# A change to a kernel

A Trainium2 kernel in raw Bass. Each change is traced through the code before it is run; then its result is given, and at the end why.

## The inputs

The reference program's inputs, by name, type and shape:

~~~text
L0_attn_x: float32 [2, 2048, 128]
L0_attn_Wq: float32 [8, 128, 128]
L0_attn_bq: float32 [8, 128]
L0_attn_Wk: float32 [8, 128, 128]
L0_attn_bk: float32 [8, 128]
L0_attn_Wv: float32 [8, 128, 128]
L0_attn_bv: float32 [8, 128]
L0_attn_Wo: float32 [8, 128, 128]
L0_attn_bo: float32 [8, 128]
L0_attn_ln1_s: float32 [8, 128]
L0_attn_ln1_b: float32 [8, 128]
L0_attn_Wf1: float32 [8, 128, 512]
L0_attn_bf1: float32 [8, 512]
L0_attn_Wf2: float32 [8, 512, 128]
L0_attn_bf2: float32 [8, 128]
L0_attn_ln2_s: float32 [8, 128]
L0_attn_ln2_b: float32 [8, 128]
L0_ffn_Wr: float32 [128, 8]
L0_ffn_W1: float32 [8, 128, 512]
L0_ffn_b1: float32 [8, 512]
L0_ffn_W2: float32 [8, 512, 128]
L0_ffn_b2: float32 [8, 128]
~~~

## The kernel

This version passes the check below. Parts that the changes do not touch are left out, as marked.

~~~python
import concourse.bass as bass
from concourse import mybir
from contextlib import ExitStack
L, D, F, E = 8, 128, 512, 8
T, P = 4096, 128
SEQ_TILES = 4
TS = 512
TILES = T // TS
STEPS = L * TILES
TT = T // P
MT = TT + E - 1
MTP = MT + 1
FC = F // P
EPS_LN, EPS_IN, EPS_Z = 1e-6, 1e-5, 1e-6
CQ, CK, CV, CF1 = 0, D, 2 * D, 3 * D
SCOLS = 3 * D + F
CO, CF2, CP = 0, D, D + F
BQ, BK, BV, BO, S1C, B1C, BF2, S2C, B2C, BF1 = range(10)
WCOLS = CP + 9 + FC
PAIRS = MTP // 2
MCOLS = 2 * F + FC
def build(nc, x, spack, wpack, wr, mpack, b2, out):
    f32, f32r, bf16, i32, u32 = mybir.dt.float32, mybir.dt.float32r, mybir.dt.bfloat16, mybir.dt.int32, mybir.dt.uint32
    ALU, ACT, AX = mybir.AluOpType, mybir.ActivationFunctionType, mybir.AxisListType
    ctx = ExitStack()
    with ctx:
        def sb(name, shape, dt=f32):
            return ctx.enter_context(nc.sbuf_tensor(name, shape, dt))
        def sem(name):
            return ctx.enter_context(nc.semaphore(name))
        xs = nc.dram_tensor("moe_in", (MTP * P, D), f32, kind="Internal").ap()
        ys = nc.dram_tensor("moe_out", (MTP * P, D), f32, kind="Internal").ap()
        x0 = sb("x0", [P, TT, D])
        xT = sb("xT", [P, T])
        w = sb("w", [P, 2, WCOLS])
        wst = sb("wst", [P, SCOLS])
        wh = sb("wh", [P, 2, SCOLS], f32r)
        wl = sb("wl", [P, 2, SCOLS], f32r)
        xh = sb("xh", [P, TS], f32r)
        xl = sb("xl", [P, TS], f32r)
        x1h = sb("x1h", [P, TS], f32r)
        x1l = sb("x1l", [P, TS], f32r)
        ident = sb("ident", [P, P])
        nil = sb("nil", [P, SCOLS])
        qz = sb("qz", [P, TILES, TS])
        mq = sb("mq", [P, 4, TS])
        kvz = sb("kvz", [P, 8, TS])
        kz, vz = kvz[:, 0:4, :], kvz[:, 4:8, :]
        xg = kvz[:, :, :].rearrange("p (t a) (b d) -> p (t a b) d", a=1, d=D)
# ... lines 50 to 56 stand in the diff
        x1 = sb("x1", [P, 2, TS])
        st = sb("st", [P, 2, 4, 6])
        ag = sb("ag", [P, 2, 4, 2])
        ve = sb("ve", [P, 2, 4])
        rstd = sb("rstd", [P, 2, 4])
        mhalf = sb("mhalf", [P, TT])
        kp = sb("kp", [P, TILES])
        kvp = sb("kvp", [P, TILES])
        ks = sb("ks", [P, 2, 6])
        nwo = sb("nwo", [P, 2, D])
# ... lines 67 to 72 left out
        wrs = sb("wrs", [P, E])
        rmx = sb("rmx", [P, TT])
        rd = sb("rd", [P, TT, E])
        re = sb("re", [P, TT, E])
        cand = sb("cand", [P, TT, E])
        cmx = sb("cmx", [P, TT])
        oh = sb("oh", [P, TT, E])
        ohb = sb("ohb", [P, TT, E], bf16)
        w8 = sb("w8", [P, E])
        psm = sb("psm", [P, TT])
        pmax = sb("pmax", [P, TT])
        tri = sb("tri", [P, P], bf16)
        onesb = sb("onesb", [P, P], bf16)
        tot = sb("tot", [P, TT, E])
        cum = sb("cum", [P, TT, E])
        onest = sb("onest", [P, TT])
        ntf = sb("ntf", [P, 4, E])
        nti = sb("nti", [P, 2, E], i32)
        slf = sb("slf", [P, TT])
        slot = sb("slot", [P, TT], u32)
        tix = sb("tix", [1, MTP])
        exf = sb("exf", [1, MTP])
        exi = sb("exi", [1, MTP], i32)
        ones_r = sb("ones_r", [1, P])
        wm = sb("wm", [P, 2, MCOLS])
        b2r = sb("b2r", [1, 2, D])
        mx = sb("mx", [P, 2, D])
        mxT = sb("mxT", [P, 2, D])
        mh = sb("mh", [P, 2, FC, P])
        my = sb("my", [P, 2, D])
        res = qz[:, 0:4, :].rearrange("p g (a d) -> p g a d", d=D)
        zero = nil[:, 0:TS]
        B = [ctx.enter_context(nc.psum_tensor(f"bank{i}", [P, TS], f32)) for i in range(8)]
        QKV, OB, O2, TOK, HB = B[0:2], B[2], B[3], B[4:6], B[6:8]
        in_x, in_w, in_r = [sem(f"in_x{i}") for i in range(4)], [sem(f"in_w{i}") for i in range(2)], sem("in_r")
        in_s, wh_d, wl_d, xh_d, xl_d, x1h_d, x1l_d = (sem(n) for n in ("in_s", "wh_d", "wl_d", "xh_d", "xl_d", "x1h_d", "x1l_d"))
        consts = sem("consts")
# ... lines 110 to 119 stand in the diff
        o_mm, o_gelu, h_mm, h_gelu, f2_mm, f2_gelu = (sem(n) for n in ("o_mm", "o_gelu", "h_mm", "h_gelu", "f2_mm", "f2_gelu"))
        y_d, tok_d, bn_d, ag_d, ve_d, rs_d, nrm_d, feat_d, xo_d = ([sem(f"{n}{i}") for i in (1, 2)] for n in
            ("y_d", "tok_d", "bn_d", "ag_d", "ve_d", "rs_d", "nrm_d", "feat_d", "xo_d"))
# ... lines 123 to 133 stand in the diff
            for j in range(LOOP.stop, STEPS + 2):
                step(j, lambda k: 0)
# ... lines 136 to 147 stand in the diff
        def lay(i):
            return i // TILES % 2
        def vec(i, c):
            return w[:, lay(i), CP + c:CP + c + 1]
        def seq(i):
            return i // SEQ_TILES % 2
        def nseq(i, n):
            return n(0.25) + i // SEQ_TILES + 1
        def wait_input(eng, a, n):
            if a >= TILES:
                eng.wait_ge(xo_d[1], n(1) + a - TILES + 1)
            else:
                eng.wait_ge(xT_d, a + 1)
            if a >= 1:
                eng.wait_ge(qkv_mm, n(3) + 3 * a)
        @block.sync
        def _(eng):
# ... lines 165 to 167 left out
            eng.dma_start(wrs[:, :], wr).then_inc(in_r, 16)
            eng.dma_start(wst[:, :], spack[0, :, :]).then_inc(in_s, 16)
# ... lines 170 to 172 left out
            xz = xs.rearrange("(p a) d -> p (a d)", p=P)
            for c in range(MTP * D // TS):
                eng.dma_start(xz[:, c * TS:(c + 1) * TS], zero).then_inc(zeroed, 16)
            def split_weights(m):
                eng.wait_ge(wl_d, m)
                eng.dma_start(wst[:, :], spack[bass.ds(m, 1), :, :].rearrange("l p c -> p (l c)")).then_inc(in_s, 16)
            def load_experts(row):
                for i in range(2):
                    ex = eng.value_load(exi[0:1, bass.ds(row + i, 1)], min_val=0, max_val=E - 1)
                    eng.dma_start(wm[:, i, :], mpack[bass.ds(ex, 1), :, :].rearrange("e p c -> p (e c)")).then_inc(m_w[i], 16)
# ... lines 183 to 191 stand in the diff
                if (j + 7) % TILES == 0 and (j + 7) // TILES < L:
                    m = (j + 7) // TILES
                    if m >= 2:
                        eng.wait_ge(xo_d[1], n(1) + j - 1)
# ... lines 196 to 206 stand in the diff
                eng.wait_ge(fin_r2, 4 * (g + 1))
                eng.dma_start(ov[g], res[:, g % 4, :, :]).then_inc(fin_st[g % 4], 16)
            for g in range(4):
                eng.wait_ge(fin_st[g], 16 * TILES // 4)
        @block.gpsimd
        def _(eng):
            eng.memset(nil[:, :], 0.0).then_inc(consts, 1)
            eng.memset(ident[:, :], 0.0).then_inc(consts, 1)
            eng.memset(mhalf[:, :], -0.5).then_inc(consts, 1)
            eng.memset(epst[:, :], EPS_LN).then_inc(consts, 1)
            eng.memset(one[:, :], 1.0).then_inc(consts, 1)
            eng.memset(onesb[:, :], 1.0).then_inc(consts, 1)
            eng.memset(onest[:, :], 1.0).then_inc(consts, 1)
            eng.memset(ones_r[:, :], 1.0).then_inc(consts, 1)
            eng.iota(w8[:, :], [[-1, E]], base=E, channel_multiplier=0, allow_small_or_imprecise_dtypes=True).then_inc(consts, 1)
            eng.iota(tix[:, :], [[1, MTP]], base=0, channel_multiplier=0, allow_small_or_imprecise_dtypes=True).then_inc(consts, 1)
            eng.wait_ge(consts, 10)
            eng.affine_select(out=ident[:, :], in_=ident[:, :], compare_op=ALU.not_equal, fill=1.0,
# ... lines 225 to 249 stand in the diff
                    norm_root(j - 2, 1, n)
                if ok(j):
                    norm_root(j, 0, n)
                if ok(a):
                    eng.wait_ge(xh_d, n(1) + a + 1)
                    eng.tensor_tensor(out=xl[:, :], in0=xT[:, tile_of(a)], in1=xh[:, :].bitcast(f32), op=ALU.subtract).then_inc(xl_d, 1)
                if ok(j):
                    eng.wait_ge(x1h_d, n(1) + j + 1)
# ... lines 258 to 282 stand in the diff
                    last.then_inc(m_h, 1)
                nc.scalar.preload_act_table_set("gelu_apprx_tanh_and_others")
            def step(j, n):
# ... lines 286 to 291 stand in the diff
                        eng.activation(hb[:, f, :], HB[f % 2][:, :], ACT.Gelu_apprx_tanh, bias=vec(j - 1, BF1 + f)).then_inc(h_gelu, 1)
                if ok(j - 2) and j % 2 == 0:
                    eng.wait_ge(feat_d[1], n(1) + j - 1)
                    eng.activation(xT[:, tile_of(j - 2)], OB[:, :], ACT.Identity, scale=vec(j - 2, S2C), bias=vec(j - 2, B2C)).then_inc(xo_d[1], 1)
                if ok(j + 6) and j % 2 == 0:
                    wait_input(eng, j + 6, n)
                    eng.activation(xh[:, :], xT[:, tile_of(j + 6)], ACT.Copy).then_inc(xh_d, 1)
                if j % 2:
                    window(j, n)
                if pair(j) is not None:
                    expert_gelus(pair(j), n)
# ... lines 303 to 311 left out
                if ok(a):
                    if a >= 4:
                        eng.wait_ge(KV_d, n(1) + a - 3)
                        eng.wait_ge(Q_d, n(1) + a - 3)
                    for c, (dst, b) in enumerate(((kz[:, a % 4, :], BK), (qz[:, a % TILES, :], BQ), (vz[:, a % 4, :], BV))):
                        if j % 2 == 0 or c == 2:
                            eng.wait_ge(qkv_mm, n(3) + 3 * a + c + 1)
                            if c == 2:
                                eng.wait_ge(qkv_ev, n(3) + 3 * a + 2)
                            eng.activation(dst, QKV[(3 * a + c) % 2][:, :], ACT.Identity, bias=vec(a, b)).then_inc(qkv_ev, 1)
            def window(j, n):
                ap = [a for a in (j + 4, j + 5) if ok(a)]
# ... lines 324 to 337 stand in the diff
                for g in sp:
                    eng.wait_ge(ln_d, n(1) + g + 1)
                    eng.activation(sz[:, g % 4, :], sz[:, g % 4, :], ACT.Exp, scale=-1.0).then_inc(s_d, 1)
                if ap or sp:
                    nc.scalar.preload_act_table_set("gelu_apprx_tanh_and_others")
            steps(eng, step)
        @block.vector
        def _(eng):
# ... lines 346 to 348 left out
            for t in range(TT):
                eng.wait_ge(st0_d, TT)
                last = eng.bn_aggr(ag0[:, t, :], st0[:, t, :])
            last.then_inc(ag0_d, 1)
            eng.wait_ge(rs0_d, 1)
            for t in range(TT):
                eng.tensor_scalar(xn[:, t, :], x0[:, t, :], ag0[:, t, 0:1], rs0[:, 1, t:t + 1],
                                  ALU.subtract, ALU.mult).then_inc(xn_d, 1)
            chain = [0]
            def link(ins):
                chain[0] += 1
# ... lines 360 to 401 stand in the diff
                    eng.tensor_tensor(out=ybuf[:, 0, :], in0=OB[:, :], in1=xT[:, tile_of(g)], op=ALU.add).then_inc(y_d[0], 1)
                else:
                    eng.wait_ge(f2_gelu, n(1) + g + 1)
                    eng.tensor_tensor(out=ybuf[:, 1, :], in0=O2[:, :], in1=x1[:, g % 2, :], op=ALU.add).then_inc(y_d[1], 1)
            def statistics(g, i, n):
                eng.wait_ge(tok_d[i], n(1) + g + 1)
                for c in range(4):
                    last = eng.bn_stats(st[:, i, c, :], TOK[i][:, c * P:(c + 1) * P])
                last.then_inc(bn_d[i], 1)
            def moments(g, i, n):
                eng.wait_ge(in_x[0], 16)
                eng.wait_ge(bn_d[i], n(1) + g + 1)
                for c in range(4):
                    last = eng.bn_aggr(ag[:, i, c, :], st[:, i, c, :])
                last.then_inc(ag_d[i], 1)
            def scale(g, i, n):
                eng.wait_ge(rs_d[i], n(1) + g + 1)
                for c in range(4):
# ... lines 420 to 427 stand in the diff
                eng.wait_ge(qkv_ev, n(3) + 3 * a + 3)
# ... lines 429 to 435 stand in the diff
                                         op0=ALU.add, op1=ALU.max).then_inc(Q_d, 1)
            def coefficients(a, n):
                s = seq(a)
                first = a % TILES - 3
                def nth(k):
                    return n(1.25) + 5 * (a // SEQ_TILES) + k
                eng.wait_ge(KV_d, n(1) + a + 1)
                eng.tensor_reduce(ks[:, s, 0:1], kp[:, first:first + 4], AX.X, ALU.add).then_inc(cchain, 1)
                eng.tensor_reduce(ks[:, s, 1:2], kvp[:, first:first + 4], AX.X, ALU.add).then_inc(cchain, 1)
                eng.wait_ge(cchain, nth(2))
                eng.tensor_scalar(ks[:, s, 2:3], ks[:, s, 0:1], 1.0 / EPS_Z, None, ALU.mult).then_inc(coef_d, 1)
                eng.tensor_scalar(ks[:, s, 3:4], ks[:, s, 0:1], 1e-30, None, ALU.max).then_inc(cchain, 1)
                eng.wait_ge(cchain, nth(3))
                eng.reciprocal(ks[:, s, 4:5], ks[:, s, 3:4]).then_inc(cchain, 1)
                eng.wait_ge(cchain, nth(4))
                eng.tensor_tensor(out=ks[:, s, 5:6], in0=ks[:, s, 1:2], in1=ks[:, s, 4:5], op=ALU.mult).then_inc(cchain, 1)
                eng.wait_ge(cchain, nth(5))
                eng.tensor_scalar(nwo[:, s, :], w[:, lay(a), CO:CO + D], ks[:, s, 5:6], -1.0, ALU.mult, ALU.mult).then_inc(nwo_d, 1)
            def step(j, n):
                a, p, g, b = j + 6, pair(j), j + 1, j + 4
                if ok(j - 2):
                    statistics(j - 2, 1, n)
                if ok(j):
                    add(j, 0, n)
                if ok(j - 2):
                    moments(j - 2, 1, n)
                if ok(j):
                    statistics(j, 0, n)
                    moments(j, 0, n)
# ... lines 465 to 471 stand in the diff
                        eng.wait_ge(feat_d[1], n(1) + j - 1)
                        eng.tensor_scalar(xT[:, tile_of(j - 2)], OB[:, :], vec(j - 2, S2C), vec(j - 2, B2C), ALU.mult, ALU.add).then_inc(xo_d[1], 1)
                    if ok(a):
                        wait_input(eng, a, n)
# ... lines 476 to 491 stand in the diff
                    eng.wait_ge(qkv_ev, n(3) + 3 * a)
# ... lines 493 to 507 stand in the diff
                    eng.tensor_scalar(bo2[:, seq(g):seq(g) + 1], QKV[(a + 1) % 2][:, 0:1], vec(g, BO), None, ALU.add).then_inc(bo_d, 1)
                if ok(j - 1):
                    add(j - 1, 1, n)
            steps(eng, step)
            for g in range(TILES):
                eng.wait_ge(fin_T, 4 * (g + 1))
                if g >= 4:
                    eng.wait_ge(fin_st[g % 4], 16)
                eng.tensor_tensor(out=res[:, g % 4, :, :], in0=B[g % 2][:, :].rearrange("p (a d) -> p a d", a=4),
                                  in1=x0[:, 4 * g:4 * g + 4, :], op=ALU.add).then_inc(fin_r1, 1)
                eng.wait_ge(fin_r1, g + 1)
                if g == 0:
                    eng.wait_ge(gathered, 16 * TT)
                for c in range(4):
                    t = 4 * g + c
                    eng.scalar_tensor_tensor(out=res[:, g % 4, c, :], in0=xg[:, t, :], scalar=pmax[:, t:t + 1],
                                             in1=res[:, g % 4, c, :], op0=ALU.mult, op1=ALU.add).then_inc(fin_r2, 1)
        @block.tensor
        def _(eng):
            eng.wait_ge(consts, 12)
            for g in range(TILES):
                eng.wait_ge(xn_d, 4 * (g + 1))
                if g >= 2:
# ... lines 531 to 545 stand in the diff
                eng.wait_ge(y_d[i], n(1) + g + 1)
                if g >= 1:
                    eng.wait_ge(nrm_d[i], n(1) + g)
                for c in range(4):
                    last = eng.transpose(TOK[i][:, c * P:(c + 1) * P], ybuf[:, i, c * P:(c + 1) * P], ident[:, :])
                last.then_inc(tok_d[i], 1)
            def to_features(g, i, n):
                eng.wait_ge(nrm_d[i], n(1) + g + 1)
                if i == 0 and g >= 2:
                    eng.wait_ge(xo_d[1], n(1) + g - 1)
                if i == 1 and g + 2 >= STEPS:
                    eng.wait_ge(xo_d[0], STEPS)
                    eng.wait_ge(xo_d[1], g)
                for c in range(4):
                    last = eng.transpose(OB[:, c * P:(c + 1) * P], nbuf[:, i, c * P:(c + 1) * P], ident[:, :])
                last.then_inc(feat_d[i], 1)
            def of_upper(out, i, c, high):
                eng.matmul(out, wh[:, lay(i), c:c + P], high, start=True, stop=False)
                eng.matmul(out, wl[:, lay(i), c:c + P], high, start=False, stop=False)
            def of_lower(out, i, c, low):
# ... lines 566 to 578 stand in the diff
                                          start=True, stop=True)
                    last.then_inc(m_f1, 1)
# ... lines 581 to 587 stand in the diff
                    last = eng.matmul(QKV[(a + 1) % 2][:, i * D:(i + 1) * D], ones_r[:, :], b2r[:, i, :], start=False, stop=True)
                last.then_inc(m_f2, 1)
            def project(a, n):
                def bank(c):
                    return QKV[(3 * a + c) % 2][:, :]
                if a % TILES == 0:
                    eng.wait_ge(in_w[lay(a)], n(1) + a // (2 * TILES) * 16 + 16)
                    eng.wait_ge(wl_d, n(0.125) + a // TILES + 1)
                eng.wait_ge(xh_d, n(1) + a + 1)
                for c in range(2):
                    if 3 * a + c >= 2:
                        eng.wait_ge(qkv_ev, n(3) + 3 * a + c - 1)
                    of_upper(bank(c), a, (CK, CQ)[c], xh[:, :])
                eng.wait_ge(xl_d, n(1) + a + 1)
                for c in range(2):
                    of_lower(bank(c), a, (CK, CQ)[c], xl[:, :]).then_inc(qkv_mm, 1)
                eng.wait_ge(qkv_ev, n(3) + 3 * a + 1)
                of_upper(bank(2), a, CV, xh[:, :])
                of_lower(bank(2), a, CV, xl[:, :]).then_inc(qkv_mm, 1)
# ... lines 607 to 615 left out
            def step(j, n):
                a, p, g = j + 6, pair(j), j - 1
                if ok(j):
                    eng.wait_ge(s_d, n(1) + j + 1)
                    if j % SEQ_TILES == 0:
# ... lines 621 to 624 left out
                    eng.matmul(OB[:, :], nwo[:, seq(j), :], sz[:, j % 4, :], start=True, stop=True).then_inc(o_mm, 1)
# ... lines 626 to 638 left out
                for f in range(FC):
# ... lines 640 to 644 left out
                                eng.wait_ge(h_gelu, n(4) + 4 * g + FC)
                            expert_up(p, n)
                    if ok(g):
                        eng.wait_ge(h_gelu, n(4) + 4 * g + f + 1)
                        last = eng.matmul(O2[:, :], W(g, CF2 + f * D), hb[:, f, :], start=(f == 0), stop=(f == FC - 1))
                        if f == FC - 1:
                            last.then_inc(f2_mm, 1)
                if ok(j):
# ... lines 653 to 659 stand in the diff
                if ok(j + 1) and (j + 1) % SEQ_TILES == 0:
# ... lines 661 to 666 stand in the diff
                if g >= 2:
                    eng.wait_ge(fin_r1, g - 1)
                for c in range(4):
                    eng.transpose(B[g % 2][:, c * P:(c + 1) * P], xT[:, g * TS + c * P:g * TS + (c + 1) * P], ident[:, :]).then_inc(fin_T, 1)
def kernel(**inputs):
    import numpy as np
    import concourse.bacc as bacc
    from concourse import mybir as mb
# ... lines 675 to 679 left out
    wf2 = at["Wf2"].reshape(L, FC, P, D).transpose(0, 2, 1, 3).reshape(L, P, FC * D)
    bf1 = at["bf1"].reshape(L, FC, P).transpose(0, 2, 1)
    spack = np.ascontiguousarray(np.concatenate([at["Wq"], at["Wk"], at["Wv"], at["Wf1"]], axis=2))
    wpack = np.ascontiguousarray(np.concatenate([at["Wo"], wf2, *vecs, bf1], axis=2))
    w2 = ff["W2"].reshape(E, FC, P, D).transpose(0, 2, 1, 3).reshape(E, P, FC * D)
    mpack = np.ascontiguousarray(np.concatenate([ff["W1"], w2, ff["b1"].reshape(E, FC, P).transpose(0, 2, 1)], axis=2))
    arrays = {"x": np.ascontiguousarray(at["x"]).reshape(T, D), "spack": spack, "wpack": wpack, "wr": np.ascontiguousarray(ff["Wr"]),
# ... lines 687 to 689 left out
    o = nc.dram_tensor("out", (T, D), mb.dt.float32, kind="ExternalOutput").ap()
    build(nc, *args, o)
    r = run(nc, [arrays], core_ids=[0])
    return r.results[0]["out"].reshape(2, T // 2, D)
~~~

## The check

Each version is built for the chip and then run in the instruction-level simulator with its race detector on. The run must end, and the outputs must be finite and agree with the reference within bounds. A version can fail by a data race, a semaphore race, a deadlock, NaN or inf, wrong values, a read of memory that it has not written, or a refusal by the build. The simulator fills memory that was never written with NaN and refuses most reads of bytes that still belong to an earlier tile.

## Change 1, to the kernel above

~~~diff
--- before.py
+++ after.py
@@ -50,7 +50,7 @@
         mk = sb("mk", [P, 4, TS])
         shx = sb("shx", [P, 8, TS])
         xn = shx[:, :, :].rearrange("p (t a) (b d) -> p (t a b) d", a=1, d=D)
-        sz = shx[:, 0:4, :]
+        sz = sb("sz", [P, 4, TS])
         hb = shx[:, 4:8, :]
         ybuf = sb("ybuf", [P, 2, TS])
         nbuf = sb("nbuf", [P, 2, TS])
@@ -110,10 +110,10 @@
         st0_d, ag0_d, ve0_d, rs0_d, xn_d = sem("st0_d"), sem("ag0_d"), sem("ve0_d"), sem("rs0_d"), sem("xn_d")
         xn_T, xT_d, logits_d, rchain, rexp = sem("xn_T"), sem("xT_d"), sem("logits_d"), sem("rchain"), sem("rexp")
         rdiff, onehot_d, counts_d, slots_d, expid_d = sem("rdiff"), sem("onehot_d"), sem("counts_d"), sem("slots_d"), sem("expid_d")
-        zeroed, scattered, gathered = sem("zeroed"), sem("scattered"), sem("gathered")
+        zeroed, scattered, gathered = sem("zeroed"), [sem(f"scattered{i}") for i in range(2)], sem("gathered")
         m_w = [sem(f"m_w{i}") for i in range(2)]
         m_T, m_xT, m_f1, m_h, m_f2, m_y, m_st = sem("m_T"), sem("m_xT"), sem("m_f1"), sem("m_h"), sem("m_f2"), sem("m_y"), sem("m_st")
-        qkv_mm, qkv_ev, min_d, exp_d = sem("qkv_mm"), sem("qkv_ev"), sem("min_d"), sem("exp_d")
+        qkv_mm, qkv_ev, min_d, exp_k, exp_q = (sem(n) for n in ("qkv_mm", "qkv_ev", "min_d", "exp_k", "exp_q"))
         K_d, KV_d, Q_d, cchain, coef_d, nwo_d, bo_mm, bo_d = (sem(n) for n in
             ("K_d", "KV_d", "Q_d", "cchain", "coef_d", "nwo_d", "bo_mm", "bo_d"))
         ln_d, s_d, eq_d = sem("ln_d"), sem("s_d"), sem("eq_d")
@@ -123,11 +123,13 @@
         fin_T, fin_r1, fin_r2, fin_st = sem("fin_T"), sem("fin_r1"), sem("fin_r2"), [sem(f"fin_st{i}") for i in range(4)]
         block = ctx.enter_context(nc.Block())
         LOOP = range(2, 50)
+        PSTEPS = (2, 4, 6, 8, 12, 14)
+        PTURN = len(PSTEPS)
         def steps(eng, step, first=-6):
             for j in range(first, LOOP.start):
                 step(j, lambda k: 0)
             with eng.Fori(0, len(LOOP) // 16, 1) as turn:
-                scaled = {k: eng.snap(turn * int(16 * k)) for k in (0.125, 0.25, 5 / 16, 1, 1.25, 2, 3, 4, 5, 15)}
+                scaled = {k: eng.snap(turn * int(16 * k)) for k in (0.125, 0.25, PTURN / 16, 1, 1.25, 2, 3, 4, 6, 18)}
                 n = scaled.get
                 for j in range(LOOP.start, LOOP.start + 16):
                     step(j, n)
@@ -136,12 +138,12 @@
         def ok(i):
             return 0 <= i < STEPS
         def pair(j):
-            if j == 0:
-                return 0
+            if j < LOOP.start:
+                return None
             if j < LOOP.stop:
                 k = (j - LOOP.start) % 16
-                return 1 + 5 * ((j - LOOP.start) // 16) + (0, 2, 6, 8, 12).index(k) if j > 0 and k in (0, 2, 6, 8, 12) else None
-            p = 1 + 5 * (len(LOOP) // 16) + (j - LOOP.stop) // 2
+                return PTURN * ((j - LOOP.start) // 16) + PSTEPS.index(k) if k in PSTEPS else None
+            p = PTURN * (len(LOOP) // 16) + (j - LOOP.stop) // 2
             return p if j % 2 == 0 and p < PAIRS else None
         def tile_of(i):
             return slice(i % TILES * TS, (i % TILES + 1) * TS)
@@ -183,9 +185,10 @@
                     eng.dma_start(b2r[0:1, i, :], b2[bass.ds(ex, 1), :]).then_inc(m_w[i], 16)
                     eng.dma_start(mx[:, i, :], xs[bass.ds((row + i) * P, P), :]).then_inc(m_w[i], 16)
             def step(j, n):
-                if j == -1:
+                if j == 1:
                     eng.wait_ge(expid_d, 1)
-                    eng.wait_ge(scattered, 16 * TT)
+                    for half in scattered:
+                        eng.wait_ge(half, 16 * TT // 2)
                     load_experts(0)
                 if j % TILES == TILES - 1 and 0 < (j + 9) // TILES < L:
                     split_weights(n(0.125) + (j + 9) // TILES)
@@ -196,11 +199,11 @@
                         eng.dma_start(w[:, m % 2, :], wpack[bass.ds(n(0.125) + m, 1), :, :].rearrange("l p c -> p (l c)")).then_inc(in_w[m % 2], 16)
                 p = pair(j)
                 if p is not None:
-                    eng.wait_ge(m_f2, n(5 / 16) + p + 1)
+                    eng.wait_ge(m_f2, n(PTURN / 16) + p + 1)
                     if p + 1 < PAIRS:
-                        load_experts(n(5 / 16) * 2 + 2 * (p + 1))
-                    eng.wait_ge(m_y, n(5 / 16) + p + 1)
-                    eng.dma_start(ys[bass.ds((n(5 / 16) + p) * (2 * P), 2 * P), :].rearrange("(i p) d -> p i d", i=2), my[:, :, :]).then_inc(m_st, 16)
+                        load_experts(n(PTURN / 16) * 2 + 2 * (p + 1))
+                    eng.wait_ge(m_y, n(PTURN / 16) + p + 1)
+                    eng.dma_start(ys[bass.ds((n(PTURN / 16) + p) * (2 * P), 2 * P), :].rearrange("(i p) d -> p i d", i=2), my[:, :, :]).then_inc(m_st, 16)
             steps(eng, step, first=-7)
             ov = out.rearrange("(g a p) d -> g p a d", p=P, a=4)
             for g in range(TILES):
@@ -225,25 +228,26 @@
                               base=0, pattern=[[-1, P]], channel_multiplier=1).then_inc(consts, 1)
             eng.affine_select(out=tri[:, :], in_=onesb[:, :], compare_op=ALU.is_gt, fill=0.0,
                               base=0, pattern=[[1, P]], channel_multiplier=-1).then_inc(consts, 1)
+            def split_weights(a, n):
+                eng.wait_ge(in_s, n(2) + 2 * a + 16)
+                eng.tensor_tensor(out=wh[:, lay(a), :], in0=wst[:, :], in1=nil[:, :], op=ALU.add).then_inc(wh_d, 1)
+                eng.wait_ge(wh_d, n(0.125) + a // TILES + 1)
+                eng.tensor_tensor(out=wl[:, lay(a), :], in0=wst[:, :], in1=wh[:, lay(a), :].bitcast(f32), op=ALU.subtract).then_inc(wl_d, 1)
             eng.wait_ge(ag0_d, 1)
             eng.tensor_scalar(rs0[:, 0, :], ag0[:, :, 1], EPS_IN, 1.0, ALU.add, ALU.mult).then_inc(ve0_d, 1)
             eng.wait_ge(ve0_d, 1)
             eng.tensor_tensor(out=rs0[:, 1, :], in0=rs0[:, 0, :], in1=mhalf[:, :], op=ALU.pow).then_inc(rs0_d, 1)
-            eng.wait_ge(slots_d, 1)
-            eng.wait_ge(zeroed, 16 * (MTP * D // TS))
-            for t in range(TT):
-                eng.indirect_dma_start(xs, bass.IndirectOffsetOnAxis(ap=slot[:, t:t + 1], axis=0),
-                                       xn[:, t, :], None).then_inc(scattered, 16)
+            split_weights(0, lambda k: 0)
+            SCATTER = {-4: (4, 5), -3: (6,), -2: (7,), -1: (0, 1), 0: (2,), 1: (3,)}
+            def scatter(first):
+                for t in range(first, first + 4):
+                    eng.indirect_dma_start(xs, bass.IndirectOffsetOnAxis(ap=slot[:, t:t + 1], axis=0),
+                                           xn[:, t, :], None).then_inc(scattered[t // (TT // 2)], 16)
             def norm_root(g, i, n):
                 eng.wait_ge(ag_d[i], n(1) + g + 1)
                 eng.tensor_tensor(out=ve[:, i, :], in0=ag[:, i, :, 1], in1=epst[:, :], op=ALU.add).then_inc(ve_d[i], 1)
                 eng.wait_ge(ve_d[i], n(1) + g + 1)
                 eng.tensor_tensor(out=rstd[:, i, :], in0=ve[:, i, :], in1=mhalf[:, 0:4], op=ALU.pow).then_inc(rs_d[i], 1)
-            def split_weights(a, n):
-                eng.wait_ge(in_s, n(2) + 2 * a + 16)
-                eng.tensor_tensor(out=wh[:, lay(a), :], in0=wst[:, :], in1=nil[:, :], op=ALU.add).then_inc(wh_d, 1)
-                eng.wait_ge(wh_d, n(0.125) + a // TILES + 1)
-                eng.tensor_tensor(out=wl[:, lay(a), :], in0=wst[:, :], in1=wh[:, lay(a), :].bitcast(f32), op=ALU.subtract).then_inc(wl_d, 1)
             def step(j, n):
                 a = j + 6
                 if ok(j - 2):
@@ -258,25 +262,32 @@
                     eng.tensor_tensor(out=x1l[:, :], in0=x1[:, j % 2, :], in1=x1h[:, :].bitcast(f32), op=ALU.subtract).then_inc(x1l_d, 1)
                 if ok(a + 1) and (a + 1) % TILES == 0:
                     split_weights(a + 1, n)
-                if j == 60:
-                    eng.wait_ge(m_st, 16 * PAIRS)
-                    eng.wait_ge(KV_d, STEPS)
-                    for t in range(TT):
+                if j == -4:
+                    eng.wait_ge(slots_d, 1)
+                    eng.wait_ge(zeroed, 16 * (MTP * D // TS))
+                if -4 <= j < 2:
+                    for q in SCATTER[j]:
+                        scatter(q * 4)
+                if 57 <= j < 61:
+                    if j == 57:
+                        eng.wait_ge(m_st, 16 * PAIRS)
+                    eng.wait_ge(KV_d, j + 4)
+                    for t in (*range(4 * (j - 57), 4 * (j - 56)), *range(4 * (j - 53), 4 * (j - 52))):
                         eng.indirect_dma_start(xg[:, t, :], None, ys,
                                                bass.IndirectOffsetOnAxis(ap=slot[:, t:t + 1], axis=0)).then_inc(gathered, 16)
-            split_weights(0, lambda k: 0)
             steps(eng, step)
         @block.scalar
         def _(eng):
             for g in range(TILES):
                 eng.wait_ge(xn_T, 4 * (g + 1))
                 eng.activation(xT[:, g * TS:(g + 1) * TS], B[g % 2][:, :], ACT.Copy).then_inc(xT_d, 1)
-            eng.wait_ge(rdiff, 1)
-            eng.activation(re[:, :, :].rearrange("p t e -> p (t e)"), rd[:, :, :].rearrange("p t e -> p (t e)"), ACT.Exp).then_inc(rexp, 1)
+            def probabilities():
+                eng.wait_ge(rdiff, 1)
+                eng.activation(re[:, :, :].rearrange("p t e -> p (t e)"), rd[:, :, :].rearrange("p t e -> p (t e)"), ACT.Exp).then_inc(rexp, 1)
             def expert_gelus(p, n):
                 nc.scalar.preload_act_table_set("gelu_and_others")
                 for i in range(2):
-                    eng.wait_ge(m_f1, n(5 / 16) * 2 + 2 * p + i + 1)
+                    eng.wait_ge(m_f1, n(PTURN / 16) * 2 + 2 * p + i + 1)
                     for f in range(FC):
                         last = eng.activation(mh[:, i, f, :], HB[i][:, f * P:(f + 1) * P], ACT.Gelu,
                                               bias=wm[:, i, 2 * F + f:2 * F + f + 1])
@@ -286,6 +297,8 @@
                 if ok(j):
                     eng.wait_ge(o_mm, n(1) + j + 1)
                     eng.activation(OB[:, :], OB[:, :], ACT.Gelu_apprx_tanh, bias=bo2[:, seq(j):seq(j) + 1]).then_inc(o_gelu, 1)
+                if j == 1:
+                    eng.wait_ge(scattered[1], 16 * TT // 2)
                 if ok(j - 1):
                     for f in range(FC):
                         eng.wait_ge(h_mm, n(4) + 4 * (j - 1) + f + 1)
@@ -324,14 +337,16 @@
                 sp = [g for g in (j + 1, j + 2) if ok(g)]
                 if ap or sp:
                     nc.scalar.preload_act_table_set("natural_log_exp_and_others")
+                if ap:
+                    eng.wait_ge(min_d, n(2) + 2 * ap[-1] + 2)
                 for a in ap:
-                    eng.wait_ge(min_d, n(2) + 2 * a + 2)
-                    eng.activation(mk[:, a % 4, :], mk[:, a % 4, :], ACT.Exp).then_inc(exp_d, 1)
-                    eng.activation(mq[:, a % 4, :], mq[:, a % 4, :], ACT.Exp).then_inc(exp_d, 1)
+                    eng.activation(mk[:, a % 4, :], mk[:, a % 4, :], ACT.Exp).then_inc(exp_k, 1)
+                for a in ap:
+                    eng.activation(mq[:, a % 4, :], mq[:, a % 4, :], ACT.Exp).then_inc(exp_q, 1)
+                if j == -3:
+                    probabilities()
                 for g in sp:
                     eng.wait_ge(Q_d, n(1) + g + 1)
-                    if j == -1 and g == 0:
-                        eng.wait_ge(scattered, 16 * TT)
                     if g % SEQ_TILES == 0:
                         eng.wait_ge(coef_d, nseq(g, n))
                     eng.activation(sz[:, g % 4, :], qz[:, g % TILES, :], ACT.Ln, scale=ks[:, seq(g), 2:3], bias=one[:, 0:1]).then_inc(ln_d, 1)
@@ -360,42 +375,45 @@
                 ins.then_inc(rchain, 1)
                 eng.wait_ge(rchain, chain[0])
             lg = B[2][:, 0:TT * E].rearrange("p (t e) -> p t e", e=E)
-            eng.wait_ge(logits_d, 1)
-            link(eng.tensor_reduce(rmx[:, :], lg, AX.X, ALU.max))
-            eng.tensor_tensor(out=rd[:, :, :], in0=lg, in1=rmx[:, :].unsqueeze(2).broadcast_to([P, TT, E]), op=ALU.subtract).then_inc(rdiff, 1)
-            eng.wait_ge(rdiff, 1)
-            link(eng.tensor_scalar(cand[:, :, :], rd[:, :, :], 0.0, None, ALU.is_ge))
-            link(eng.tensor_tensor(out=cand[:, :, :], in0=cand[:, :, :], in1=w8[:, :].unsqueeze(1).broadcast_to([P, TT, E]), op=ALU.mult))
-            link(eng.tensor_reduce(cmx[:, :], cand[:, :, :], AX.X, ALU.max))
-            link(eng.tensor_tensor(out=oh[:, :, :], in0=cand[:, :, :], in1=cmx[:, :].unsqueeze(2).broadcast_to([P, TT, E]), op=ALU.is_equal))
-            eng.tensor_copy(ohb[:, :, :], oh[:, :, :]).then_inc(onehot_d, 1)
-            eng.wait_ge(rexp, 1)
-            link(eng.tensor_reduce(psm[:, :], re[:, :, :], AX.X, ALU.add))
-            link(eng.reciprocal(pmax[:, :], psm[:, :]))
-            eng.wait_ge(counts_d, 1)
-            rank = B[4][:, 0:TT * E].rearrange("p (t e) -> p t e", e=E)
-            link(eng.tensor_copy(tot[:, :, :], B[3][:, 0:TT * E].rearrange("p (t e) -> p t e", e=E)))
-            for e in range(E):
-                last = eng.tensor_tensor_scan(cum[:, :, e], onest[:, :], tot[:, :, e], 0.0, ALU.mult, ALU.add)
-            link(last)
-            link(eng.tensor_scalar(ntf[:, 0, :], cum[:, TT - 1, :], float(P - 1), None, ALU.add))
-            link(eng.tensor_copy(nti[:, 0, :], ntf[:, 0, :]))
-            link(eng.tensor_scalar(nti[:, 1, :], nti[:, 0, :], 7, None, ALU.logical_shift_right))
-            link(eng.tensor_copy(ntf[:, 1, :], nti[:, 1, :]))
-            link(eng.tensor_tensor_scan(ntf[:, 2, :], onest[:, 0:E], ntf[:, 1, :], 0.0, ALU.mult, ALU.add))
-            link(eng.tensor_tensor(out=ntf[:, 3, :], in0=ntf[:, 2, :], in1=ntf[:, 1, :], op=ALU.subtract))
-            link(eng.tensor_tensor(out=cum[:, :, :], in0=cum[:, :, :], in1=tot[:, :, :], op=ALU.subtract))
-            link(eng.tensor_tensor(out=cum[:, :, :], in0=rank, in1=cum[:, :, :], op=ALU.add))
-            link(eng.scalar_tensor_tensor(out=cum[:, :, :], in0=ntf[:, 3, :].unsqueeze(1).broadcast_to([P, TT, E]), scalar=float(P),
-                                          in1=cum[:, :, :], op0=ALU.mult, op1=ALU.add))
-            link(eng.tensor_tensor(out=cum[:, :, :], in0=cum[:, :, :], in1=oh[:, :, :], op=ALU.mult))
-            link(eng.tensor_reduce(slf[:, :], cum[:, :, :], AX.X, ALU.add))
-            eng.tensor_copy(slot[:, :], slf[:, :]).then_inc(slots_d, 1)
-            link(eng.tensor_scalar(exf[:, :], tix[:, :], 0.0, -1.0, ALU.mult, ALU.add))
-            for e in range(E):
-                link(eng.scalar_tensor_tensor(out=exf[:, :], in0=tix[:, :], scalar=ntf[0:1, 3, e:e + 1],
-                                              in1=exf[:, :], op0=ALU.is_ge, op1=ALU.add))
-            eng.tensor_copy(exi[:, :], exf[:, :]).then_inc(expid_d, 1)
+            def choose():
+                eng.wait_ge(logits_d, 1)
+                link(eng.tensor_reduce(rmx[:, :], lg, AX.X, ALU.max))
+                eng.tensor_tensor(out=rd[:, :, :], in0=lg, in1=rmx[:, :].unsqueeze(2).broadcast_to([P, TT, E]), op=ALU.subtract).then_inc(rdiff, 1)
+                eng.wait_ge(rdiff, 1)
+                link(eng.tensor_scalar(cand[:, :, :], rd[:, :, :], 0.0, None, ALU.is_ge))
+                link(eng.tensor_tensor(out=cand[:, :, :], in0=cand[:, :, :], in1=w8[:, :].unsqueeze(1).broadcast_to([P, TT, E]), op=ALU.mult))
+                link(eng.tensor_reduce(cmx[:, :], cand[:, :, :], AX.X, ALU.max))
+                link(eng.tensor_tensor(out=oh[:, :, :], in0=cand[:, :, :], in1=cmx[:, :].unsqueeze(2).broadcast_to([P, TT, E]), op=ALU.is_equal))
+                eng.tensor_copy(ohb[:, :, :], oh[:, :, :]).then_inc(onehot_d, 1)
+            def place():
+                eng.wait_ge(counts_d, 1)
+                rank = B[4][:, 0:TT * E].rearrange("p (t e) -> p t e", e=E)
+                link(eng.tensor_copy(tot[:, :, :], B[3][:, 0:TT * E].rearrange("p (t e) -> p t e", e=E)))
+                for e in range(E):
+                    last = eng.tensor_tensor_scan(cum[:, :, e], onest[:, :], tot[:, :, e], 0.0, ALU.mult, ALU.add)
+                link(last)
+                link(eng.tensor_scalar(ntf[:, 0, :], cum[:, TT - 1, :], float(P - 1), None, ALU.add))
+                link(eng.tensor_copy(nti[:, 0, :], ntf[:, 0, :]))
+                link(eng.tensor_scalar(nti[:, 1, :], nti[:, 0, :], 7, None, ALU.logical_shift_right))
+                link(eng.tensor_copy(ntf[:, 1, :], nti[:, 1, :]))
+                link(eng.tensor_tensor_scan(ntf[:, 2, :], onest[:, 0:E], ntf[:, 1, :], 0.0, ALU.mult, ALU.add))
+                link(eng.tensor_tensor(out=ntf[:, 3, :], in0=ntf[:, 2, :], in1=ntf[:, 1, :], op=ALU.subtract))
+                link(eng.tensor_tensor(out=cum[:, :, :], in0=cum[:, :, :], in1=tot[:, :, :], op=ALU.subtract))
+                link(eng.tensor_tensor(out=cum[:, :, :], in0=rank, in1=cum[:, :, :], op=ALU.add))
+                link(eng.scalar_tensor_tensor(out=cum[:, :, :], in0=ntf[:, 3, :].unsqueeze(1).broadcast_to([P, TT, E]), scalar=float(P),
+                                              in1=cum[:, :, :], op0=ALU.mult, op1=ALU.add))
+                link(eng.tensor_tensor(out=cum[:, :, :], in0=cum[:, :, :], in1=oh[:, :, :], op=ALU.mult))
+                link(eng.tensor_reduce(slf[:, :], cum[:, :, :], AX.X, ALU.add))
+                eng.tensor_copy(slot[:, :], slf[:, :]).then_inc(slots_d, 1)
+                link(eng.tensor_scalar(exf[:, :], tix[:, :], 0.0, -1.0, ALU.mult, ALU.add))
+                for e in range(E):
+                    link(eng.scalar_tensor_tensor(out=exf[:, :], in0=tix[:, :], scalar=ntf[0:1, 3, e:e + 1],
+                                                  in1=exf[:, :], op0=ALU.is_ge, op1=ALU.add))
+                eng.tensor_copy(exi[:, :], exf[:, :]).then_inc(expid_d, 1)
+            def probability():
+                eng.wait_ge(rexp, 1)
+                link(eng.tensor_reduce(psm[:, :], re[:, :, :], AX.X, ALU.add))
+                link(eng.reciprocal(pmax[:, :], psm[:, :]))
             def add(g, i, n):
                 if i == 0:
                     eng.wait_ge(o_gelu, n(1) + g + 1)
@@ -420,8 +438,13 @@
                     last = eng.tensor_scalar(nbuf[:, i, c * P:(c + 1) * P], TOK[i][:, c * P:(c + 1) * P], ag[:, i, c, 0:1],
                                              rstd[:, i, c:c + 1], ALU.subtract, ALU.mult)
                 last.then_inc(nrm_d[i], 1)
+            def negatives(a, n):
+                eng.wait_ge(qkv_ev, n(3) + 3 * a + 1)
+                eng.tensor_scalar(mk[:, a % 4, :], kz[:, a % 4, :], 0.0, None, ALU.min).then_inc(min_d, 1)
+                eng.wait_ge(qkv_ev, n(3) + 3 * a + 2)
+                eng.tensor_scalar(mq[:, a % 4, :], qz[:, a % TILES, :], 0.0, None, ALU.min).then_inc(min_d, 1)
             def sums(a, n):
-                eng.wait_ge(exp_d, n(2) + 2 * a + 1)
+                eng.wait_ge(exp_k, n(1) + a + 1)
                 eng.scalar_tensor_tensor(out=mk[:, a % 4, :], in0=kz[:, a % 4, :], scalar=1.0, in1=mk[:, a % 4, :],
                                          op0=ALU.add, op1=ALU.max, accum_out=kp[:, a % TILES:a % TILES + 1]).then_inc(K_d, 1)
                 eng.wait_ge(K_d, n(1) + a + 1)
@@ -429,7 +452,7 @@
                 eng.scalar_tensor_tensor(out=vz[:, a % 4, :], in0=vz[:, a % 4, :], scalar=1.0, in1=mk[:, a % 4, :],
                                          op0=ALU.mult, op1=ALU.mult, accum_out=kvp[:, a % TILES:a % TILES + 1]).then_inc(KV_d, 1)
             def queries(a, n):
-                eng.wait_ge(exp_d, n(2) + 2 * a + 2)
+                eng.wait_ge(exp_q, n(1) + a + 1)
                 eng.tensor_scalar(mq[:, a % 4, :], mq[:, a % 4, :], -1.0, 1.0, ALU.add, ALU.add).then_inc(eq_d, 1)
                 eng.wait_ge(eq_d, n(1) + a + 1)
                 eng.scalar_tensor_tensor(out=qz[:, a % TILES, :], in0=qz[:, a % TILES, :], scalar=1.0, in1=mq[:, a % 4, :],
@@ -465,7 +488,7 @@
                 if ok(j - 2):
                     scale(j - 2, 1, n)
                 if p is not None:
-                    eng.wait_ge(m_T, n(5 / 16) + p + 1)
+                    eng.wait_ge(m_T, n(PTURN / 16) + p + 1)
                     eng.tensor_copy(mxT[:, :, :], QKV[a % 2][:, 0:2 * P].rearrange("p (i t) -> p i t", i=2)).then_inc(m_xT, 1)
                 if j % 2:
                     if ok(j - 2):
@@ -476,16 +499,14 @@
                         eng.tensor_copy(xh[:, :], xT[:, tile_of(a)]).then_inc(xh_d, 1)
                 if ok(j):
                     scale(j, 0, n)
-                if ok(b):
-                    sums(b, n)
-                    if b % SEQ_TILES == 3:
-                        coefficients(b, n)
-                    queries(b, n)
                 if ok(j) and j % 2:
                     eng.wait_ge(feat_d[0], n(1) + j + 1)
                     eng.tensor_scalar(x1[:, j % 2, :], OB[:, :], vec(j, S1C), vec(j, B1C), ALU.mult, ALU.add).then_inc(xo_d[0], 1)
                     eng.wait_ge(xo_d[0], n(1) + j + 1)
                     eng.tensor_copy(x1h[:, :], x1[:, j % 2, :]).then_inc(x1h_d, 1)
+                if ok(b) and b % SEQ_TILES == 3:
+                    sums(b, n)
+                    coefficients(b, n)
                 if ok(a) and j % 2:
                     if a >= 4:
                         eng.wait_ge(KV_d, n(1) + a - 3)
@@ -493,15 +514,25 @@
                     for c, (dst, v) in enumerate(((kz[:, a % 4, :], BK), (qz[:, a % TILES, :], BQ))):
                         eng.wait_ge(qkv_mm, n(3) + 3 * a + c + 1)
                         eng.tensor_scalar(dst, QKV[(3 * a + c) % 2][:, :], vec(a, v), None, ALU.add).then_inc(qkv_ev, 1)
-                if ok(a):
-                    eng.wait_ge(qkv_ev, n(3) + 3 * a + 1)
-                    eng.tensor_scalar(mk[:, a % 4, :], kz[:, a % 4, :], 0.0, None, ALU.min).then_inc(min_d, 1)
-                    eng.wait_ge(qkv_ev, n(3) + 3 * a + 2)
-                    eng.tensor_scalar(mq[:, a % 4, :], qz[:, a % TILES, :], 0.0, None, ALU.min).then_inc(min_d, 1)
+                if ok(b) and b % SEQ_TILES != 3:
+                    sums(b, n)
+                if j % 2 == 0:
+                    for i in (b - 1, b):
+                        if ok(i):
+                            queries(i, n)
+                    for i in (a - 1, a):
+                        if ok(i):
+                            negatives(i, n)
+                if j == -6:
+                    choose()
+                if j == -5:
+                    place()
+                if j == -3:
+                    probability()
                 if p is not None:
-                    eng.wait_ge(m_f2, n(5 / 16) + p + 1)
+                    eng.wait_ge(m_f2, n(PTURN / 16) + p + 1)
                     if p >= 1:
-                        eng.wait_ge(m_st, n(5) + 16 * p)
+                        eng.wait_ge(m_st, n(6) + 16 * p)
                     eng.tensor_copy(my[:, :, :], QKV[(a + 1) % 2][:, 0:2 * D].rearrange("p (i d) -> p i d", i=2)).then_inc(m_y, 1)
                 if ok(g) and g % SEQ_TILES == 0:
                     eng.wait_ge(bo_mm, nseq(g, n))
@@ -531,15 +562,17 @@
                     eng.wait_ge(xT_d, g - 1)
                 for c in range(4):
                     eng.transpose(B[g % 2][:, c * P:(c + 1) * P], xn[:, 4 * g + c, :], ident[:, :]).then_inc(xn_T, 1)
-            eng.wait_ge(in_r, 16)
-            for t in range(TT):
-                eng.wait_ge(xT_d, t // 4 + 1)
-                last = eng.matmul(B[2][:, t * E:(t + 1) * E], xT[:, t * P:(t + 1) * P], wrs[:, :], start=True, stop=True)
-            last.then_inc(logits_d, 1)
-            eng.wait_ge(onehot_d, 1)
-            ohv = ohb[:, :, :].rearrange("p t e -> p (t e)")
-            eng.matmul(B[3][:, 0:TT * E], onesb[:, :], ohv, start=True, stop=True)
-            eng.matmul(B[4][:, 0:TT * E], tri[:, :], ohv, start=True, stop=True).then_inc(counts_d, 1)
+            def logits():
+                eng.wait_ge(in_r, 16)
+                for t in range(TT):
+                    eng.wait_ge(xT_d, t // 4 + 1)
+                    last = eng.matmul(B[2][:, t * E:(t + 1) * E], xT[:, t * P:(t + 1) * P], wrs[:, :], start=True, stop=True)
+                last.then_inc(logits_d, 1)
+            def counts():
+                eng.wait_ge(onehot_d, 1)
+                ohv = ohb[:, :, :].rearrange("p t e -> p (t e)")
+                eng.matmul(B[3][:, 0:TT * E], onesb[:, :], ohv, start=True, stop=True)
+                eng.matmul(B[4][:, 0:TT * E], tri[:, :], ohv, start=True, stop=True).then_inc(counts_d, 1)
             def W(i, c, width=D):
                 return w[:, lay(i), c:c + width]
             def to_tokens(g, i, n):
@@ -566,13 +599,13 @@
                 return eng.matmul(out, wh[:, lay(i), c:c + P], low, start=False, stop=True)
             def expert_rows(p, a, n):
                 for i in range(2):
-                    eng.wait_ge(m_w[i], n(15) + 48 * p + 48)
+                    eng.wait_ge(m_w[i], n(18) + 48 * p + 48)
                 eng.wait_ge(qkv_ev, n(3) + 3 * a - 1)
                 for i in range(2):
                     last = eng.transpose(QKV[a % 2][:, i * P:(i + 1) * P], mx[:, i, :], ident[:, :])
                 last.then_inc(m_T, 1)
             def expert_up(p, n):
-                eng.wait_ge(m_xT, n(5 / 16) + p + 1)
+                eng.wait_ge(m_xT, n(PTURN / 16) + p + 1)
                 for i in range(2):
                     for f in range(FC):
                         last = eng.matmul(HB[i][:, f * P:(f + 1) * P], wm[:, i, f * P:(f + 1) * P], mxT[:, i, :],
@@ -581,7 +614,7 @@
             def expert_down(p, a, n):
                 eng.wait_ge(qkv_ev, n(3) + 3 * a + 2)
                 for i in range(2):
-                    eng.wait_ge(m_h, n(5 / 16) * 2 + 2 * p + i + 1)
+                    eng.wait_ge(m_h, n(PTURN / 16) * 2 + 2 * p + i + 1)
                     for f in range(FC):
                         eng.matmul(QKV[(a + 1) % 2][:, i * D:(i + 1) * D], mh[:, i, f, :], wm[:, i, F + f * D:F + (f + 1) * D],
                                    start=(f == 0), stop=False)
@@ -653,7 +686,7 @@
                     to_features(j, 0, n)
                 if ok(a):
                     if pair(j - 1) is not None:
-                        eng.wait_ge(m_y, n(5 / 16) + pair(j - 1) + 1)
+                        eng.wait_ge(m_y, n(PTURN / 16) + pair(j - 1) + 1)
                     project(a, n)
                 if p is not None:
                     expert_down(p, a, n)
@@ -661,6 +694,10 @@
                     eng.wait_ge(nwo_d, nseq(j + 1, n))
                     eng.wait_ge(qkv_ev, n(3) + min(3 * a + 2, 3 * STEPS))
                     eng.matmul(QKV[(a + 1) % 2][:, 0:1], W(j + 1, CO), ks[:, seq(j + 1), 5:6], start=True, stop=True).then_inc(bo_mm, 1)
+                if j == -6:
+                    logits()
+                if j == -5:
+                    counts()
             steps(eng, step)
             for g in range(TILES):
                 eng.wait_ge(xo_d[1], STEPS - TILES + g + 1)
~~~

### Trace

1. Diff inventory, in order.
- `sz` gets its own `[P,4,TS]` buffer; `xn` and `hb` stay in `shx`.
- `scattered` becomes two semaphores; `exp_d` becomes `exp_k` and `exp_q`.
- `PSTEPS` and `PTURN = 6` replace the five-pair turn, with scale keys 6/16, 6 and 18. `pair` returns None below j=2, so pair 0 moves from j=0 into the loop.
- Sync: `load_experts(0)` moves to j==1 and waits both halves.
- Pool: `split_weights(0)` comes earlier; scatters are spread over j=-4..1, gathers over j=57..60.
- Scalar: `probabilities` moves into window -3, a `scattered[1]` wait appears at j==1, the exps are regrouped.
- Vector: router code becomes `choose`, `place`, `probability`; `sums`, `queries` and `negatives` are reordered; the `m_st` wait uses `n(6)`.
- PE: `logits` and `counts` move to the ends of steps -6 and -5.

2. Space. Large buffers: x0, xT, qz, kvz, shx at 16384 each = 81920; mq, mk, sz, the four x splits at 8192 each = 32768; wh and wl 14336; wm 8224; w 5224; wst and nil 7168; ybuf, nbuf, x1, mh 16384. That is about 166 KB. Router and small buffers add roughly 17 KB. About 183 KB against about 208 KiB, so there is room.

3. Does the early `project(0)` overwrite banks 0 and 1 while ScalarE still copies them to `xT`? The old `logits` waited `xT_d` 8 first. Now `project(0)` waits `xh_d` ≥ 1, incremented by a ScalarE activation placed after all eight copies. The Trainium skill's PSUM page says the ScalarE queue is strict FIFO, and the copies precede that activation, as with `last.then_inc(m_h, 1)`. Ordered.

4. Router banks. `logits` writes bank 2 (OB), `counts` writes 3 and 4. `choose` reads OB in vector step -6, `place` reads 3 and 4 in step -5. OB's next write at j=0 waits `s_d` 1, whose Ln waits `coef_d` 1 from vector step -1, after the linked reads. The first TOK and O2 writes come later still.

5. Startup deadlock? Step -6: scalar evacuates a=0, `negatives(0)` waits `qkv_ev` 2, PE ends `project(0)` with `qkv_ev` 1, then `logits`, then `choose`. Step -5: vector writes xh(1), evacuates c=0,1 of a=1, then enters `place`; PE has `onehot_d` already. Scalar window -5 waits `min_d` 2, which is met. Window -3 waits `min_d` 6, from `negatives(2)` at j=-4, and `rdiff`. `probability` then gets `rexp`. No cycle.

6. Scatter against reuse. Rows t≥16 occupy `shx[:,4:8]` = `hb`; they are issued at j=-4..-2 on `scattered[1]`, 16 DMAs, total 256. Scalar waits 256 at j==1 before the first `hb` write. Rows t<16 lie in `shx[:,0:4]`, which `sz` no longer overwrites. Sync waits 256 on both; Pool step 1 needs the spack load sync issued at j=-1, so it can reach its last scatter.

7. Exp regrouping. Even j runs `negatives` for (j+5, j+6). Window j+1 takes (j+5, j+6) and waits `min_d` 2(j+6)+2, exactly the produced count. `sums(j+4)` at odd j needs `exp_k` j+5, issued by the same step's window; `queries` for (j+3, j+4) at even j needs `exp_q` from window j-1. At j=-1, coefficients come before evacuation, while window -1 blocks on `coef_d` 1 only after its exps. At j=59, `[63]` waits `min_d` 128, made at j=58. `queries(63)` at j=60 serves window 61.

8. Does `negatives(j+6)` overwrite `mk` while `sums(j+2)` uses it? It waits `qkv_ev` from a scalar evacuation that waited `KV_d` and `Q_d` at a-3. For j+5 the vector engine waited for `KV_d` at a-3 itself. Closed.

9. Gathers. At j=57 the targets are kz slot 0 and vz slot 0, last used by a=60, and the wait is `KV_d` 61. At j=60: slot 3, `KV_d` 64. Also `m_st` 320 = 16*20.

10. Pair arithmetic. j=4,6,8,10,14,16 give static p=0..5; three turns give 18, and j=50, 52 give 18 and 19. `n(18)` is 288 = 48*6 per turn, `n(6)` is 96 = 16*6. `load_experts` increments each `m_w` by 48. The constants agree.

11. Python conditions on static p inside `Fori`. Vector has:
`if p >= 1: eng.wait_ge(m_st, n(6) + 16 * p)` before `tensor_copy(my, ...)`. Formerly pair 0 ran at j=0 outside the loop, so loop pairs had p≥1 and the wait was always emitted. Now the loop body at j=4 has p=0, so the wait is not emitted. On turn 0 that is real pair 0, where nothing is pending. On turn 1 the same instruction is pair 6 (j=20), on turn 2 pair 12 (j=36).

12. Is the `my` write at pair 6 ordered after the store of pair 5 some other way? Pair 5 at j=16: sync waits `m_y` 6 and issues `dma_start(ys..., my)`, signalled only by `m_st`. Vector at pair 6 waits `m_T`, `qkv_ev` and `m_f2` 7, none of which stems from that store. `m_f2` 7 depends on `m_w`, whose loads for pair 6 sync issued before pair 5's store. Sync never waits `m_st`; Pool waits it only at j=57. The needed `m_st` ≥ 96 is absent.

13. Could a later DMA from sync close it? At j=17 sync issues the `w` load, and PE waits `in_w` at j=18, which leads to vector at j=20. That load follows the store in issue order only. The DMA page of the Trainium skill says completion is not FIFO per issuing engine and that ordering comes from the completion semaphore, so this is no order. `Fori` visibly adds no cross-engine wait; its counts run on through `n`.

14. Is the gap more than a formality? Four steps separate the store from the overwrite, so values probably survive in practice, which argues against F. Yet a DMA read of `my` and a VectorE write of `my` stay unordered, certain in structure on turns 1 and 2. In the other printed pair code no `p >= 1` guard appears; `p + 1 < PAIRS` is true for every p in the loop, as it should be.

15. Forecast: startup, router, exp grouping, scatter and gather all close. The one open place is `my`: the race detector should report pair 6's copy against pair 5's store. What speaks for a pass is only a detector that credits queue order through the j=17 load.

Verdict before the run: it fails with a data race (chance of passing: 12 in 100).

### Result

The version passed the check.

## Why change 1 passed

A near version failed with a data race:

~~~text
RaceCondition: Single-core race (core 0)
WRITE(wm) without proper synchronization with prior op WRITE(wm) that updates m_w0 to 304, but this WRITE only waited on m_w0 >= 288. Both are SDMA packets (numbered per (queue, engine) ring, over the whole run, in the order their producers registered them): prior is packets on HWDGE queue of SP (qSPDynamicHW) engines 0,1,2,3,4,5,6,7,8,9,10,11,12,13,14,15 (#63 on engine 0); current is packets on HWDGE queue of SP (qSPDynamicHW) engines 0,1,2,3,4,5,6,7,8,9,10,11,12,13,14,15 (#71 on engine 0): same ring (engine 0), but no packet from #63 up to (not including) #71 carries DMB or WB, and a bit on  [cut]
[cut]
~~~

From that version to this one:

~~~diff
--- before.py
+++ after.py
@@ -186,5 +186,5 @@
                     eng.dma_start(mx[:, i, :], xs[bass.ds((row + i) * P, P), :]).then_inc(m_w[i], 16)
             def step(j, n):
-                if j == 2:
+                if j == 1:
                     eng.wait_ge(expid_d, 1)
                     for half in scattered:
~~~

The easiest place to break is the first expert load on sync, under `if j == 1:`. `steps` traces j = -7..1 once, in Python, and traces j = 2..17 as the body of `eng.Fori`, which runs three times. The scatters now run until Pool's step 1 and pair 0 sits at j=4, so the load moved close to that border. At j=1 it is still emitted once, and `m_w[i]` rises by 48 per pair, as `n(18) + 48 * p + 48` expects.

With `if j == 2:` the load is in the loop body and repeats every turn with `row` 0. At the end of turn 0, pair 5's step has issued pair 6's load: its `wm` write takes `m_w0` from 288 to 304. The next turn starts with a second `load_experts(0)`, whose `wm` write has waited only for 288. Those are the message's numbers. The deciding rule is the code's: a test on static `j` inside `Fori` holds on every turn.

The missing `m_st` wait before pairs 6 and 12 is covered. After pair 5's store from `my`, sync issues the `w` load at j=17; PE waits for it through `in_w` in `project(24)` at j=18, before pair 6's `m_T`. The Trainium skill's DMA page says a later descriptor's completion in one engine's queue guarantees that earlier ones have finished reading. Both transfers span 128 partitions, so all 16 engines. That the checker credits this is likely.

On a chip. No chip run of this version is shown, and a pass in the simulator leaves that open.

The trace in hindsight. Step 13 went wrong. It found the chain, the j=17 load, the `in_w` wait and then vector at j=20, but dismissed it with "That load follows the store in issue order only". It assumed that the store's write must have completed. The hazard is against the store's read of `my`, and the DMA page separates the two: a later descriptor's completion in one engine's queue guarantees that earlier ones have finished reading, not writing. So step 12's "none of which stems from that store" is also false, since `m_T` 7 follows `project(24)` on PE. Pair 12 has the same cover: store at j=32, load at j=33, `project(40)` at j=34, copy at j=36. Step 14's claim that the read and the write of `my` "stay unordered, certain in structure" and step 15's "The one open place is `my`" rest on the same error and are false too.

No step asked on which side of `LOOP.start` the line `if j == 1:` falls, though step 11 applied just that question to `if p >= 1:`. Step 3 quotes `last.then_inc(m_h, 1)`, which has no bearing on the order of the `xT` copies.

To carry over. When one-time work moves near a rolled loop, check that its static step number lies outside the body. When a buffer that a DMA reads is reused without that DMA's own semaphore, check whether a later, awaited DMA on the same engines and queue already proves the read finished.
